# A change to a kernel

A Trainium2 kernel in raw Bass. Each change is traced through the code before it is run; then its result is given, and at the end why.

## The inputs

From the reference program:

~~~python
kernel_name = 'mk_macaron_d2_jaxref_r8_605f00'
~~~

The reference program's inputs, by name, type and shape:

~~~text
L0_attn_X: float32 [16, 512, 128]
L0_attn_W_Q: float32 [8, 128, 16]
L0_attn_W_K: float32 [8, 128, 16]
L0_attn_W_V: float32 [8, 128, 16]
L0_attn_W_G: float32 [128, 128]
L0_attn_W_O: float32 [128, 128]
L0_attn_gn_weight: float32 [128]
L0_attn_gn_bias: float32 [128]
L0_ffn_kernel: float32 [128, 128]
L0_ffn_bias: float32 [128]
L0_ffn_a: float32 [128, 16]
L0_ffn_b: float32 [16, 128]
L1_attn_Wq: float32 [128, 128]
L1_attn_Wk: float32 [128, 128]
L1_attn_Wv: float32 [256, 128]
L1_attn_Wg: float32 [256, 128]
L1_attn_Wo: float32 [128, 256]
L1_attn_gnorm_w: float32 [64]
L1_ffn_w_router: float32 [128]
L1_ffn_W1: float32 [128, 512]
L1_ffn_b1: float32 [512]
L1_ffn_W2: float32 [512, 128]
L1_ffn_b2: float32 [128]
~~~

## The kernel

This version passes the check below. Parts that the changes do not touch are left out, as marked.

~~~python
from contextlib import ExitStack
import numpy as np
import concourse.bass as bass
from concourse import mybir
ALU = mybir.AluOpType
ACT = mybir.ActivationFunctionType
AX = mybir.AxisListType
F32 = mybir.dt.float32
BF16 = mybir.dt.bfloat16
I32 = mybir.dt.int32
P = 128
NB, NT = 16, 4
S = NT * P
G = 2
EPS = 1e-5
H0, E0 = 8, 16
H1, K1, V1 = 4, 32, 64
VF = H1 * V1
FH = 512
NF = FH // P
TOPK = S // 2
REP, ROUNDS = 8, 8
BANK = 512
BK = 96
LN_STEPS = ("stats", "mv", "sq", "ve", "rstd", "xn", "t", "xt")
X0, X1, X2 = 5, 6, 7
class Slot:
    def __init__(self, k, counts, parity, loads=None):
        self.k, self.counts, self.parity = k, counts, parity
        self.loads = loads
    def count(self, d):
        return self.counts[d + 2]
    def batch(self, d):
        return self.k + d
    def buf(self, d):
        return (self.parity + d) % 2
def run_slots(eng, slot, start, loads=False):
    def peeled(k):
        slot(Slot(k, [start + k + d + 1 for d in range(-2, 3)], k % 2, 16 * ((k + 2) // 2 + 1)),
             prepare=k + 1 < NB, score=0 <= k < NB, complete=k >= 1)
# ... lines 41 to 50 left out
def program(nc, x, wq0, wk0, wv0, wg0, wo0, gnw, gnb, kern, bias, fa, fb,
            wq1, wk1, wv1, wg1, wo1, gcol, wr, w1, b1, w2, b2,
            ident_d, tri_d, bd0_d, bd1_d, hm_d, rot0_d, rot1_d, blk_d, rs_d, out):
    with ExitStack() as ctx:
        def sb(name, shape, dt=F32):
            return ctx.enter_context(nc.sbuf_tensor(name, shape, dt))
        def sem(name):
            return ctx.enter_context(nc.semaphore(name))
# ... lines 59 to 90 left out
        x1 = [sb(f"x1_{p}", [P, NT, P]) for p in range(2)]
        gate = [sb(f"gate{p}", [P, NT * VF]) for p in range(2)]
        x2 = sb("x2", [P, NT, P])
        xn = {n: sb(f"xn_{n}", [P, NT, P]) for n in "pc"}
        st6 = {n: sb(f"st6_{n}", [P, NT, 6]) for n in "pc"}
        mv = {n: sb(f"mv_{n}", [P, 5, NT]) for n in "pc"}
        ve = {n: sb(f"ve_{n}", [P, NT]) for n in "pc"}
        rstd = {n: sb(f"rstd_{n}", [P, NT]) for n in "pc"}
        xt = {n: sb(f"xt_{n}", [P, NT, P]) for n in ("p", "c", "r")}
        qkr = sb("qkr", [P, 2, NT, P])
        ra = sb("ra", [P, 2 * S])
# ... lines 102 to 117 left out
        PS = ctx.enter_context(nc.psum_tensor("ps", [P, 8 * BANK], F32))
        def bank(k, a=0, n=BANK):
            return PS[:, k * BANK + a:k * BANK + a + n]
# ... lines 121 to 126 left out
        srep = srep_f.rearrange("p (j b r) -> p j b r", j=NT, b=NB)
        names = [f"{st}_{k}" for st in ("ln_f1", "ln_ret", "ln_f2", "ln_mod") for k in LN_STEPS]
        names += [f"{k}{c}" for k in ("sc", "msk", "h", "act") for c in range(4)]
        names += ["ffn1", "x1", "qk", "v_mm", "vv", "g_mm", "prod", "qkr", "v", "tanh", "gate", "tqk", "qm", "state",
                  "um", "um1", "state_sum", "av0", "av1", "av2", "y", "sq", "var", "gve", "grstd", "yn", "ynw", "ynb",
                  "gy", "tg", "gt", "wo", "x2", "ffn2", "x3", "rprod", "score", "mod", "ystore", "base"]
# ... lines 133 to 135 left out
        def wait(eng, name, count):
            if not isinstance(count, int) or count > 0:
                eng.wait_ge(s[name], count)
        block = ctx.enter_context(nc.Block())
        @block.sync
        def _(sp):
            def load_x(b, p):
                sp.dma_start(xin[p][:], x[bass.ds(b, 1)].rearrange("a (j p) n -> (a p) j n", p=P)) \
                    .then_inc(s[f"x_in{p}"], 16)
            def load(dst, src):
                sp.dma_start(dst, src).then_inc(s["w_load"], 16)
            load_x(0, 0)
            load_x(1, 1)
            with nc.allow_non_contiguous_dma("weights, once"):
# ... lines 150 to 154 left out
                load(brow[0:1, 1, :], b2.rearrange("(a n) -> a n", a=1))
                for n, w in enumerate((wq0, wk0, wv0)):
                    load(w_qkvg[:, n, :].rearrange("p (h e) -> p h e", h=H0), w.rearrange("h p e -> p h e"))
                load(w_qkvg[:, 3, :], wg0)
                load(w_o0[:], wo0)
                load(gnw_b[:], gnw.rearrange("(a n) -> a n", a=1).to_broadcast((P, P)))
                load(gnb_b[:], gnb.rearrange("(a n) -> a n", a=1).to_broadcast((P, P)))
                load(w_qkv1[:, 0:P], wq1)
                load(w_qkv1[:, P:2 * P], wk1)
# ... lines 164 to 178 left out
            def store_x(b):
                sp.dma_start(out[bass.ds(b, 1)].rearrange("a (j p) n -> (a p) j n", p=P),
                             base[:, bass.ds(b * S, S)].rearrange("p (j n) -> p j n", j=NT)).then_inc(s["store"], 16)
# ... lines 182 to 188 left out
        N_LOADS = 30
        @block.tensor
        def _(pe):
            def transpose4(st, src, k, count):
                wait(pe, f"{st}_xn", count)
                for j in range(NT):
                    mm = nc.tensor.transpose(bank(k, j * P, P), src[:, j, :], ident[:])
                mm.then_inc(s[f"{st}_t"], 1)
            def tilewise(out_at, xt_src, w, n, signal=None):
                for j in range(NT):
                    mm = nc.tensor.matmul(out_at(j), xt_src[:, j, :], w, start=True, stop=True,
                                          skip_group_check=True)
                if signal:
                    mm.then_inc(s[signal], 1)
            def ffn(st, src, k, count, signal):
                wait(pe, f"{st}_xt", count)
                nc.tensor.matmul(bank(k), ones_b[:], bias_f[:].rearrange("p j n -> p (j n)"),
                                 start=True, stop=False, skip_group_check=True)
                for j in range(NT):
                    mm = nc.tensor.matmul(bank(k, j * P, P), src[:, j, :], w_ffn[:],
                                          start=False, stop=(j == NT - 1), skip_group_check=True)
                mm.then_inc(s[signal], 1)
            def project_qk(w, signal):
                for q in range(2):
                    for j in range(NT):
                        mm = nc.tensor.matmul(bank(X1 + q, j * P, P), xt["p"][:, j, :], w[q], start=True, stop=True,
                                              skip_group_check=True)
                mm.then_inc(s[signal], 1)
            def transpose_qk(k, count):
                wait(pe, "qkr", count)
                for q in range(2):
                    for j in range(NT):
                        mm = nc.tensor.transpose(bank(k + q, j * P, P), qkr[:, q, j, :], ident[:])
                mm.then_inc(s["tqk"], 1)
            def states(k, width):
                for c in range(NT - 1):
                    mm = nc.tensor.matmul(bank(k, c * width, width), qkr[:, 1, c, :], vv[:, c, 0:width],
                                          start=True, stop=True, skip_group_check=True)
                mm.then_inc(s["state"], 1)
            def scores(c, k, heads):
                for g in range(heads // 4):
                    mm = nc.tensor.matmul(bank(k + g), kt[:, c * P:(c + 1) * P],
                                          qm[:, (c * heads + 4 * g) * P:(c * heads + 4 * g + 4) * P],
                                          start=True, stop=True)
                mm.then_inc(s[f"sc{c}"], 1)
            def attend(a, c, sl, heads):
# ... lines 235 to 242 left out
                for h in range(heads):
                    off = at + (h // 2 * P if a == "b" else 0)
                    mm = nc.tensor.matmul(PS[:, off:off + P], sc[c % 2][:, h * P:(h + 1) * P],
                                          vm[:, (c * heads + h) * P:(c * heads + h + 1) * P],
                                          start=(c == 0 and h == 0), stop=(h == heads - 1),
                                          skip_group_check=True)
                mm.then_inc(s["y"] if c == NT - 1 else s[f"av{c}"], 1)
            def routed_up(f, k):
                nc.tensor.matmul(bank(k), w1_s[:, f, :], xt["r"][:].rearrange("p j n -> p (j n)"),
                                 start=True, stop=True).then_inc(s[f"h{f}"], 1)
            def routed_down(f, count):
                wait(pe, f"act{f}", count)
                if f == 0:
                    nc.tensor.matmul(bank(X0), ones_b[:], bias_2[:].rearrange("p j n -> p (j n)"),
                                     start=True, stop=False, skip_group_check=True)
                for j in range(NT):
                    mm = nc.tensor.matmul(bank(X0, j * P, P), hid[:, f, j * P:(j + 1) * P],
                                          w2_s[:, f, :], start=False, stop=(f == NF - 1 and j == NT - 1),
                                          skip_group_check=True)
                if f == NF - 1:
                    mm.then_inc(s["mod"], 1)
            pe.wait_ge(s["w_load"], 16 * N_LOADS)
            nc.tensor.transpose(PS[0:16, 0:P], fa_s, ident[:]).then_inc(s["w_pe"], 1)
            pe.wait_ge(s["w_act"], 1)
            nc.tensor.matmul(bank(1, 0, P), faT, fb_s, start=True, stop=True).then_inc(s["w_pe"], 1)
            pe.wait_ge(s["w_step"], W_STEPS)
            pe.wait_ge(s["w_pool"], W_POOL)
            def slot_a(sl, prepare, score, complete):
                now, new, old = sl.count(0), sl.count(1), sl.count(-1)
                if score:
                    wait(pe, "qm", now)
                    scores(0, 0, H0)
                if prepare:
                    wait(pe, "ystore", sl.count(-2))
                    transpose4("ln_f1", xn["p"], X0, new)
                if score:
                    wait(pe, "um", now)
                    scores(1, 2, H0)
                if complete:
                    wait(pe, "gy", old)
                    for j in range(NT):
                        mm = nc.tensor.transpose(bank(X1, j * P, P), t2[:, j * P:(j + 1) * P], ident[:])
                    mm.then_inc(s["tg"], 1)
                if prepare:
                    ffn("ln_f1", xt["p"], X2, new, "ffn1")
                if complete:
                    wait(pe, "gt", old)
                    tilewise(lambda j: bank(X0, j * P, P), gt[:, 0, :].rearrange("p (j n) -> p j n", j=NT), w_o0[:],
                             P, "wo")
                if score:
                    attend("a", 0, sl, H0)
                    scores(2, 0, H0)
                    attend("a", 1, sl, H0)
                if prepare:
                    transpose4("ln_ret", xn["p"], X1, new)
                if score:
                    scores(3, 2, H0)
                if complete:
                    transpose4("ln_f2", xn["c"], X2, old)
                if prepare:
                    wait(pe, "ln_ret_xt", new)
                    if complete:
                        wait(pe, "ln_f2_xt", old)
                    project_qk([w_qkvg[:, 0, :], w_qkvg[:, 1, :]], "qk")
                if complete:
                    ffn("ln_f2", xt["c"], X0, old, "ffn2")
                if score:
                    wait(pe, "msk2", now)
                if prepare:
                    for n in range(2):
                        tilewise(lambda j: bank(n, j * P, P), xt["p"], w_qkvg[:, 2 + n, :], P,
                                 "g_mm" if n else "v_mm")
                if score:
                    attend("a", 2, sl, H0)
                    attend("a", 3, sl, H0)
                if prepare:
                    transpose_qk(X1, new)
                    wait(pe, "vv", new)
                    states(2, P)
                if complete:
                    transpose4("ln_mod", xn["c"], X0, old)
                if prepare:
                    wait(pe, "gate", new)
                if complete:
                    wait(pe, "ln_mod_xt", old)
                    for f, k in enumerate((1, 3, 0, 1)):
                        if f == 2 and prepare:
                            wait(pe, "v", new)
                        if f == 3:
                            wait(pe, "act0", old)
                        routed_up(f, k)
                    for f in range(NF):
                        routed_down(f, old)
            def slot_b(sl, prepare, score, complete):
                now, new, old = sl.count(0), sl.count(1), sl.count(-1)
                if score:
                    wait(pe, "qm", now)
                    scores(0, 0, H1)
                    scores(1, 1, H1)
                if prepare:
                    wait(pe, "ystore", sl.count(-2))
                    transpose4("ln_ret", xn["p"], X0, new)
                if complete:
                    wait(pe, "gy", old)
                    if score:
                        wait(pe, "um", now)
                    for k in range(2):
                        for j in range(NT):
                            mm = nc.tensor.transpose(bank(X1 + k, j * P, P),
                                                     t2[:, j * VF + k * P:j * VF + (k + 1) * P], ident[:])
                    mm.then_inc(s["tg"], 1)
                if score:
                    attend("b", 0, sl, H1)
                    scores(2, 2, H1)
                    attend("b", 1, sl, H1)
                if complete:
                    if prepare:
                        wait(pe, "ln_ret_xt", new)
                    else:
                        wait(pe, "ystore", sl.count(-2))
                    wait(pe, "gt", old)
                    for j in range(NT):
                        for k in range(2):
                            mm = nc.tensor.matmul(bank(X0, j * P, P), gt[:, k, j * P:(j + 1) * P], w_o1[:, k, :],
                                                  start=(k == 0), stop=(k == 1), skip_group_check=True)
                    mm.then_inc(s["wo"], 1)
                if prepare:
                    wait(pe, "ln_ret_xt", new)
                    if score and not complete:
                        wait(pe, "um", now)
                    project_qk([w_qkv1[:, 0:P], w_qkv1[:, P:2 * P]], "qk")
                if score:
                    wait(pe, "msk2", now)
                    scores(3, 2, H1)
                if prepare:
                    tilewise(lambda j: bank(j // 2, (j % 2) * VF, VF), xt["p"], w_qkv1[:, 2 * P:], VF, "v_mm")
                if score:
                    attend("b", 2, sl, H1)
                    attend("b", 3, sl, H1)
                if prepare:
                    wait(pe, "prod", new)
                    tilewise(lambda j: bank(X1 + j // 2, (j % 2) * VF, VF), xt["p"], w_g1[:], VF, "g_mm")
                if complete:
                    transpose4("ln_mod", xn["c"], X0, old)
                if prepare:
                    wait(pe, "v", new)
# ... lines 389 to 392 left out
                if prepare:
                    wait(pe, "gate", new)
                if complete:
                    routed_up(1, X1)
                    routed_up(2, X2)
                    wait(pe, "act0", old)
                    routed_up(3, 0)
# ... lines 400 to 411 left out
                    pe.wait_ge(s["k_dve"], n0 + K_HEAD + K_ROUND * r + K_ROUND - 1)
                    nc.tensor.matmul(bank(1, 0, 1), blkb[:], rankb.bitcast(BF16)[:, 0:1],
                                     start=True, stop=True).then_inc(s["k_pe"], 1)
                pe.wait_ge(s["k_dve"], n0 + K_STEPS - 1)
                for j in range(NT):
                    mm = nc.tensor.transpose(bank(0, j * P, P), msk_a[:, j * P:(j + 1) * P], ident[:])
                mm.then_inc(s["k_pe"], 1)
            run_slots(pe, slot_a, 0)
            pe.wait_ge(s["ystore"], NB)
            topk(0)
            pe.wait_ge(s["k_dve"], K_STEPS)
            run_slots(pe, slot_b, NB)
            pe.wait_ge(s["ystore"], 2 * NB)
            topk(K_STEPS)
        @block.scalar
        def _(act):
            def copy_xt(st, dst, k, count):
                wait(act, f"{st}_t", count)
                nc.scalar.copy(dst[:].rearrange("p j n -> p (j n)"), bank(k)).then_inc(s[f"{st}_xt"], 1)
            def hidden(f, k, count):
                wait(act, f"h{f}", count)
                nc.scalar.activation(hid[:, f, :], bank(k), ACT.Gelu_apprx_tanh,
                                     bias=b1_s[:, f:f + 1]).then_inc(s[f"act{f}"], 1)
            def store_y(sl):
                wait(act, "mod", sl.count(-1))
                nc.scalar.copy(yall[:, bass.ds(sl.batch(-1) * S, S)], bank(X0)).then_inc(s["ystore"], 1)
            def masked_q(a, k, h, heads):
                dst = qm[:, 0:NT * heads * P].rearrange("p (j h n) -> p j h n", j=NT, h=heads)[:, :, h, :]
                col = h if a == "a" else H0 + h
                return nc.scalar.activation(dst, bank(k).rearrange("p (j n) -> p j n", j=NT), ACT.Copy,
                                            scale=hm[:, col:col + 1])
            def load(dst, src):
                act.dma_start(dst, src).then_inc(s["w_load"], 16)
            with nc.allow_non_contiguous_dma("weights, once"):
                load(w_o1[:], wo1.rearrange("(k p) n -> p k n", p=P))
                load(gcol_s[:], gcol)
                load(wr_b[:], wr.rearrange("(a n) -> a n", a=1).to_broadcast((P, P)))
                load(w1_s[:].rearrange("p f n -> p (f n)"), w1)
                load(b1_s[:], b1.rearrange("(f p) -> p f", p=P))
                load(w2_s[:], w2.rearrange("(f p) n -> p f n", p=P))
            act.wait_ge(s["w_pool"], 1)
            nc.scalar.activation(gve[:, 0:1], mhalf[:, 0:1], ACT.Gelu_apprx_tanh)
            act.wait_ge(s["w_pe"], 1)
            nc.scalar.copy(faT, PS[0:16, 0:P]).then_inc(s["w_act"], 1)
            act.wait_ge(s["w_load"], 16 * N_LOADS)
            act.wait_ge(s["vm_zero"], 1)
            def slot_a(sl, prepare, score, complete):
                now, new, old = sl.count(0), sl.count(1), sl.count(-1)
                if prepare:
                    copy_xt("ln_f1", xt["p"], X0, new)
                if complete:
                    wait(act, "tg", old)
                    nc.scalar.copy(gt[:, 0, :], bank(X1)).then_inc(s["gt"], 1)
                if prepare:
                    copy_xt("ln_ret", xt["p"], X1, new)
                if complete:
                    copy_xt("ln_f2", xt["c"], X2, old)
                if prepare:
                    wait(act, "v_mm", new)
                    nc.scalar.copy(vv[:, :, 0:P], bank(0).rearrange("p (j n) -> p j n", j=NT)).then_inc(s["vv"], 1)
                    wait(act, "g_mm", new)
                    wait(act, "gate", now)
                    nc.scalar.activation(th[:, 0:S], bank(1), ACT.Tanh, scale=0.5).then_inc(s["tanh"], 1)
                if score:
                    wait(act, "y", now)
                    nc.scalar.activation(sq[:, 0:S], bank(4), ACT.Square).then_inc(s["sq"], 1)
                if prepare:
                    for j in range(NT):
                        blocks = vm[:, j * H0 * P:(j + 1) * H0 * P]
                        dst = bass.AP(blocks.tensor, blocks.offset, [blocks.ap[0], [P + E0, H0], [1, E0]])
                        last = nc.scalar.copy(dst, bank(0, j * P, P).rearrange("p (h e) -> p h e", h=H0))
                    last.then_inc(s["v"], 1)
                if complete:
                    copy_xt("ln_mod", xt["r"], X0, old)
                if prepare:
                    wait(act, "tqk", new)
                    nc.scalar.copy(kt[:], bank(X2))
                    nc.scalar.copy(qt[:], bank(X1))
                    for h in range(2):
                        masked_q("a", X1, h, H0)
                for g in range(4):
                    if complete:
                        hidden(g, (1, 3, 0, 1)[g], old)
                    if prepare:
                        for h in range(2 + g + g // 2, 3 + g + (g + 1) // 2):
                            last = masked_q("a", X1, h, H0)
                        if g == 3:
                            last.then_inc(s["qm"], 1)
                if complete:
                    store_y(sl)
            def slot_b(sl, prepare, score, complete):
                now, new, old = sl.count(0), sl.count(1), sl.count(-1)
                if prepare:
                    copy_xt("ln_ret", xt["p"], X0, new)
                if complete:
                    wait(act, "tg", old)
                    nc.scalar.copy(gt[:].rearrange("p k n -> p (k n)"), PS[:, X1 * BANK:(X2 + 1) * BANK]) \
                        .then_inc(s["gt"], 1)
                if prepare:
                    wait(act, "v_mm", new)
                    nc.scalar.copy(vv[:].rearrange("p j n -> p (j n)"), PS[:, 0:2 * BANK]).then_inc(s["vv"], 1)
                if score:
                    wait(act, "y", now)
                    nc.scalar.activation(sq[:], PS[:, 3 * BANK:5 * BANK], ACT.Square).then_inc(s["sq"], 1)
                if prepare:
                    for j in range(NT):
                        blocks = vm[:, j * H1 * P:(j + 1) * H1 * P]
                        dst = bass.AP(blocks.tensor, blocks.offset, [blocks.ap[0], [2 * P, 2], [P + V1, 2], [1, V1]])
                        last = nc.scalar.copy(dst, bank(j // 2, (j % 2) * VF, VF)
                                              .rearrange("p (a b e) -> p a b e", a=2, b=2))
                    last.then_inc(s["v"], 1)
                if prepare:
                    wait(act, "g_mm", new)
                    wait(act, "gate", now)
                    nc.scalar.activation(th, PS[:, X1 * BANK:(X2 + 1) * BANK], ACT.Tanh, scale=0.5) \
                        .then_inc(s["tanh"], 1)
                if complete:
                    copy_xt("ln_mod", xt["r"], X0, old)
                if prepare:
                    wait(act, "tqk", new)
                    nc.scalar.copy(kt[:], bank(2))
                    nc.scalar.copy(qt[:], bank(1))
                for g in range(4):
                    if prepare:
                        last = masked_q("b", 1, g, H1)
                        if g == 3:
                            last.then_inc(s["qm"], 1)
                    if complete:
                        hidden(g, (0, X1, X2, 0)[g], old)
                if complete:
                    store_y(sl)
            def sigmoid(total):
                act.wait_ge(s["score"], total)
                nc.scalar.activation(wcol[:], scol[:], ACT.Tanh, scale=0.5).then_inc(s["k_act"], 1)
            run_slots(act, slot_a, 0)
            sigmoid(NB)
            act.wait_ge(s["vm_zero"], 2)
            act.wait_ge(s["k_dve"], K_STEPS)
            run_slots(act, slot_b, NB)
# ... lines 551 to 558 left out
        def _(pool):
            def root(st, n, count):
                wait(pool, f"{st}_ve", count)
                nc.gpsimd.tensor_tensor(rstd[n][:], ve[n][:], mhalf[:, 0:NT], ALU.pow).then_inc(s[f"{st}_rstd"], 1)
            def group_root(n, count):
                wait(pool, "gve", count)
                nc.gpsimd.tensor_tensor(grstd[:, 0:n], gve[:, 0:n], mhalf[:, 0:n], ALU.pow) \
                    .then_inc(s["grstd"], 1)
            def sum_states(n, count):
                wait(pool, "um", count)
                nc.gpsimd.tensor_tensor(um[:, 1, 0:n], um[:, 1, 0:n], um[:, 0, 0:n], ALU.add).then_inc(s["um1"], 1)
                wait(pool, "um1", count)
                nc.gpsimd.tensor_tensor(um[:, 2, 0:n], um[:, 2, 0:n], um[:, 1, 0:n], ALU.add) \
                    .then_inc(s["state_sum"], 1)
            def tiles_of(w):
                return w[:].rearrange("p (a n) -> p a n", a=1).to_broadcast((P, NT, P))
            def router_product(st, count):
                wait(pool, f"{st}_xn", count)
                nc.gpsimd.tensor_tensor(rp[:], xn["c"][:], tiles_of(wr_b), ALU.mult).then_inc(s["rprod"], 1)
            nc.gpsimd.memset(mhalf[:], -0.5).then_inc(s["w_pool"], 1)
            nc.gpsimd.memset(ones_b[:], 1.0).then_inc(s["w_pool"], 1)
# ... lines 580 to 585 left out
            def slot_a(sl, prepare, score, complete):
# ... lines 587 to 599 left out
                if complete:
                    root("ln_f2", "c", old)
                    root("ln_mod", "c", old)
                    router_product("ln_mod", old)
                if score:
                    group_root(4 * H0, now)
            def slot_b(sl, prepare, score, complete):
                now, new, old = sl.count(0), sl.count(1), sl.count(-1)
                if prepare:
                    root("ln_ret", "p", new)
                if score:
                    sum_states(VF, now)
                if complete:
                    root("ln_mod", "c", old)
                    router_product("ln_mod", old)
                if score:
                    group_root(4 * H1, now)
# ... lines 617 to 626 left out
        def _(dve):
# ... lines 628 to 644 left out
            def normalise(st, n, src, count):
                wait(dve, f"{st}_rstd", count)
                for j in range(NT):
                    last = nc.vector.tensor_scalar(xn[n][:, j, :], src[:, j, :], mv[n][:, 0, j:j + 1],
                                                   rstd[n][:, j:j + 1], ALU.subtract, ALU.mult)
                last.then_inc(s[f"{st}_xn"], 1)
            def flat(ap):
                return ap.rearrange("p j n -> p (j n)")
            def residual(k, src, dst, done, signal, count):
                wait(dve, done, count)
                nc.vector.tensor_tensor(flat(dst[:]), bank(k), flat(src[:]), ALU.add).then_inc(s[signal], 1)
                wait(dve, signal, count)
            def rotate(count):
                wait(dve, "qk", count)
                qk = PS[:, X1 * BANK:(X2 + 1) * BANK]
                swapped = qk.rearrange("p (m e) -> p m e", e=2)[:, :, ::-1]
                nc.vector.tensor_tensor(ra[:], qk, rot[:, 0], ALU.mult)
                nc.vector.tensor_tensor(rb[:].rearrange("p (m e) -> p m e", e=2), swapped,
                                        rot[:, 1].rearrange("p (m e) -> p m e", e=2), ALU.mult) \
                    .then_inc(s["prod"], 1)
                wait(dve, "prod", count)
                nc.vector.tensor_tensor(qkr[:].rearrange("p q j n -> p (q j n)"), ra[:], rb[:], ALU.add) \
                    .then_inc(s["qkr"], 1)
            def causal(c, k, heads, sl):
                wait(dve, f"sc{c}", sl.count(0))
                if c < 2:
                    wait(dve, "y", sl.count(-1))
                else:
                    wait(dve, f"av{c - 2}", sl.count(0))
                m = tri[:].rearrange("p (a n) -> p a n", a=1).to_broadcast((P, heads, P))
                nc.vector.tensor_tensor(sc[c % 2][:, 0:heads * P].rearrange("p (h n) -> p h n", h=heads),
                                        PS[:, k * BANK:k * BANK + heads * P].rearrange("p (h n) -> p h n", h=heads),
                                        m, ALU.mult).then_inc(s[f"msk{c}"], 1)
            def mask_states(k, width, bd, count):
                wait(dve, "state", count)
                nc.vector.tensor_tensor(um[:, :, 0:width],
                                        PS[:, k * BANK:k * BANK + 3 * width].rearrange("p (c n) -> p c n", c=3),
                                        bd[:].rearrange("p (a n) -> p a n", a=1).to_broadcast((P, 3, width)),
                                        ALU.mult).then_inc(s["um"], 1)
            def keep_base(sl):
                nc.vector.scalar_tensor_tensor(base[:, bass.ds(sl.batch(-1) * S, S)], flat(xn["c"][:]), 0.5,
                                               flat(x2[:]), ALU.mult, ALU.add).then_inc(s["base"], 1)
            def router_sum(sl):
                wait(dve, "rprod", sl.count(-1))
                nc.vector.tensor_reduce(scol[:, bass.ds(sl.batch(-1) * NT, NT)], rp[:], AX.X, ALU.add) \
                    .then_inc(s["score"], 1)
            def head_sums(heads, width, count):
                n = NT * heads
                wait(dve, "sq", count)
                nc.vector.tensor_reduce(gve[:, 0:n], sq[:, 0:n * width].rearrange("p (h e) -> p h e", e=width),
                                        AX.X, ALU.add).then_inc(s["var"], 1)
                wait(dve, "var", count)
                nc.vector.tensor_scalar(gve[:, 0:n], gve[:, 0:n], 1.0 / width, EPS, ALU.mult, ALU.add) \
                    .then_inc(s["gve"], 1)
            def head_norm(k, heads, width, count):
                n = NT * heads
                wait(dve, "grstd", count)
                nc.vector.tensor_tensor(t2[:, 0:n * width].rearrange("p (h e) -> p h e", e=width),
                                        PS[:, k * BANK:k * BANK + n * width].rearrange("p (h e) -> p h e", e=width),
                                        grstd[:, 0:n].rearrange("p (h a) -> p h a", a=1).to_broadcast((P, n, width)),
                                        ALU.mult).then_inc(s["yn"], 1)
            def kept_tiles(sl, d):
                return base[:, bass.ds(sl.batch(d) * S, S)].rearrange("p (j n) -> p j n", j=NT)
            def combine(sl, d, dst, signal):
                for j in range(NT):
                    at = sl.batch(d) * S + j * P
                    last = nc.vector.scalar_tensor_tensor(
                        dst[:, j, :], yall[:, bass.ds(at, P)], wcol[:, bass.ds(sl.batch(d) * NT + j, 1)],
                        base[:, bass.ds(at, P)], ALU.mult, ALU.add)
                last.then_inc(s[signal], 1)
            def ahead(sl):
                return not isinstance(sl.k, int) or sl.k + 2 < NB
            def input_statistics(p, landed, count):
                wait(dve, f"x_in{p}", landed)
                statistics("ln_f1", "p", xin[p], count)
            input_statistics(0, 16, 1)
            steps = [0]
            def step(ins):
                steps[0] += 1
                ins.then_inc(s["w_step"], 1)
                dve.wait_ge(s["w_step"], steps[0])
            dve.wait_ge(s["w_load"], 16 * N_LOADS)
            step(nc.vector.tensor_reduce(amax[:, 0:1], kern_s, AX.X, ALU.max, apply_absolute_value=True))
            dve.wait_ge(s["w_pool"], 4)
            step(nc.vector.tensor_scalar(brow[0:1, 0, :], brow[0:1, 0, :], 0.5, None, ALU.mult))
            for n, dst in enumerate((bias_f, bias_2)):
                src = brow[0:1, n, :]
                for part in range(3):
                    row = dst[32 * part:32 * part + 1, 0, :]
                    step(nc.vector.tensor_copy(row, src))
                    if part < 2:
                        step(nc.vector.tensor_tensor(bres[0:1, n, part, :], src, row, ALU.subtract))
                        src = bres[0:1, n, part, :]
                    for j in range(1, NT):
                        step(nc.vector.tensor_copy(dst[32 * part:32 * part + 1, j, :], row))
            wv = w_qkvg[:, 2, :].rearrange("p (h e) -> p h e", h=H0)
            step(nc.vector.tensor_reduce(vmean[:], wv, AX.X, ALU.add))
            step(nc.vector.tensor_scalar(vmean[:], vmean[:], -1.0 / E0, None, ALU.mult))
            step(nc.vector.tensor_tensor(wv, wv, vmean[:].rearrange("p (h a) -> p h a", a=1)
                                         .to_broadcast((P, H0, E0)), ALU.add))
            step(nc.vector.tensor_scalar(w_o0[:], w_o0[:], 0.5, None, ALU.mult))
            step(nc.vector.tensor_scalar(w_o1[:], w_o1[:], gcol_s[:, 0:1], 0.5, ALU.mult, ALU.mult))
            step(nc.vector.tensor_copy(blkb[:], blk))
            dve.wait_ge(s["w_pool"], 5)
            step(nc.vector.tensor_scalar(amax[:, 2:3], amax[:, 1:2], 1.0 / 7.0, None, ALU.mult))
            step(nc.vector.reciprocal(amax[:, 3:4], amax[:, 2:3]))
            big_round = 1.5 * 2.0 ** 23
            step(nc.vector.tensor_scalar(w_ffn[:], kern_s, amax[:, 3:4], big_round, ALU.mult, ALU.add))
            step(nc.vector.tensor_scalar(w_ffn[:], w_ffn[:], -big_round, 7.0, ALU.add, ALU.min))
            step(nc.vector.tensor_scalar(w_ffn[:], w_ffn[:], -8.0, amax[:, 2:3], ALU.max, ALU.mult))
            dve.wait_ge(s["w_pe"], 2)
            step(nc.vector.tensor_tensor(w_ffn[:], w_ffn[:], bank(1, 0, P), ALU.add))
            step(nc.vector.tensor_scalar(w_ffn[:], w_ffn[:], 0.5, None, ALU.mult))
            assert steps[0] == W_STEPS, steps[0]
            def slot_a(sl, prepare, score, complete):
                now, new, old = sl.count(0), sl.count(1), sl.count(-1)
                xi, x_new, x_old = xin[sl.buf(1)], x1[sl.buf(1)], x1[sl.buf(-1)]
                if complete:
                    head_norm(4, H0, E0, old)
                if prepare:
                    normalise("ln_f1", "p", xi, new)
                if score:
                    causal(0, 0, H0, sl)
                if complete:
                    wait(dve, "ynb", old)
                    nc.vector.tensor_tensor(t2[:, 0:S], t2[:, 0:S], gate[sl.buf(-1)][:, 0:S], ALU.mult) \
                        .then_inc(s["gy"], 1)
                if score:
                    causal(1, 2, H0, sl)
                if complete:
                    residual(X0, x_old, x2, "wo", "x2", old)
                if prepare:
                    residual(X2, xi, x_new, "ffn1", "x1", new)
                    statistics("ln_ret", "p", x_new, new)
                if complete:
                    statistics("ln_f2", "c", x2, old)
                if prepare:
                    normalise("ln_ret", "p", x_new, new)
                if score:
                    causal(2, 0, H0, sl)
                if complete:
                    normalise("ln_f2", "c", x2, old)
                if score:
                    causal(3, 2, H0, sl)
                if complete:
                    residual(X0, x2, x2, "ffn2", "x3", old)
                    statistics("ln_mod", "c", x2, old)
                if prepare:
                    rotate(new)
                if complete:
                    normalise("ln_mod", "c", x2, old)
                if prepare:
                    wait(dve, "tanh", new)
                    nc.vector.scalar_tensor_tensor(gate[sl.buf(1)][:, 0:S], th[:, 0:S], 1.0, bank(1),
                                                   ALU.add, ALU.mult).then_inc(s["gate"], 1)
                if score:
                    head_sums(H0, E0, now)
# ... lines 802 to 810 left out
            def slot_b(sl, prepare, score, complete):
# ... lines 812 to 819 left out
                if complete:
                    residual(X0, kept_tiles(sl, -1), x2, "wo", "x2", old)
                    statistics("ln_mod", "c", x2, old)
                if score:
# ... lines 824 to 828 left out
                if prepare:
                    wait(dve, "tanh", new)
                    nc.vector.scalar_tensor_tensor(gate[sl.buf(1)][:], th, 1.0, PS[:, X1 * BANK:(X2 + 1) * BANK],
                                                   ALU.add, ALU.mult).then_inc(s["gate"], 1)
                if score:
                    head_sums(H1, V1, now)
# ... lines 835 to 844 left out
                if score:
                    head_norm(3, H1, V1, now)
                    wait(dve, "yn", now)
                    nc.vector.tensor_tensor(t2[:], t2[:], gate[sl.buf(0)][:], ALU.mult).then_inc(s["gy"], 1)
                if prepare:
                    mask_states(X1, VF, bd1, new)
            def topk(n0, total, pes, act_done):
                n = [n0]
                def step(ins):
                    n[0] += 1
                    ins.then_inc(s["k_dve"], 1)
                    dve.wait_ge(s["k_dve"], n[0])
                dve.wait_ge(s["score"], total)
                dve.wait_ge(s["ystore"], total)
                step(nc.vector.tensor_copy(srep, scol[:].rearrange("p (b j a) -> p j b a", j=NT, a=1)
                                           .to_broadcast((P, NT, NB, REP))))
                dve.wait_ge(s["k_pe"], pes + 1)
                step(nc.vector.tensor_copy(srow, bank(0)))
                step(nc.vector.tensor_reduce(amax[:, 0:1], srow, AX.X, ALU.max, apply_absolute_value=True))
                step(nc.vector.tensor_scalar(amax[:, 0:1], amax[:, 0:1], 1e-30, None, ALU.max))
                step(nc.vector.tensor_scalar(amax[:, 1:2].bitcast(I32), amax[:, 0:1].bitcast(I32), 0x7f800000, None,
                                             ALU.bitwise_and))
                step(nc.vector.tensor_scalar(amax[:, 1:2], amax[:, 1:2], 2.0, None, ALU.mult))
                step(nc.vector.reciprocal(amax[:, 2:3], amax[:, 1:2]))
                step(nc.vector.tensor_scalar(srow, srow, amax[:, 2:3], None, ALU.mult))
                step(nc.vector.memset(zero, 0.0))
                lo, hi, thr, cnt = amax[:, 0:1], amax[:, 1:2], amax[:, 2:3], amax[:, 3:4]
                step(nc.vector.memset(lo, -1.0))
                assert n[0] - n0 == K_HEAD
                for r in range(ROUNDS):
                    width = 2.0 / REP ** (r + 1)
                    step(nc.vector.tensor_tensor(thr, rs[:, r:r + 1], lo, ALU.add))
                    step(nc.vector.tensor_scalar(msk_a, srow, thr, None, ALU.is_ge, ALU.add, accum_out=cnt))
                    step(nc.vector.tensor_scalar(rankb.bitcast(BF16)[:, 0:1], cnt, float(TOPK), None, ALU.is_ge))
                    dve.wait_ge(s["k_pe"], pes + r + 2)
                    if r == ROUNDS - 1:
                        step(nc.vector.tensor_scalar(hi, bank(1, 0, 1), 1.0, width, ALU.add, ALU.mult))
                        step(nc.vector.tensor_tensor(hi, hi, lo, ALU.add))
                    step(nc.vector.scalar_tensor_tensor(lo, bank(1, 0, 1), width, lo, ALU.mult, ALU.add))
                step(nc.vector.tensor_scalar(msk_a, srow, hi, None, ALU.is_ge, ALU.add, accum_out=cnt))
                step(nc.vector.scalar_tensor_tensor(msk_b, srow, lo, msk_a, ALU.is_ge, ALU.subtract))
                step(nc.vector.tensor_scalar(cnt, cnt, -1.0, float(TOPK), ALU.mult, ALU.add))
                step(nc.vector.tensor_tensor_scan(pre, msk_b, zero, 0.0, ALU.add, ALU.add))
                step(nc.vector.scalar_tensor_tensor(pre, pre, cnt, msk_b, ALU.is_le, ALU.mult))
                step(nc.vector.tensor_tensor(msk_a, msk_a, pre, ALU.add))
                dve.wait_ge(s["k_act"], act_done)
                step(nc.vector.tensor_scalar(wcol[:], wcol[:], 1.0, 0.25, ALU.add, ALU.mult))
                dve.wait_ge(s["k_pe"], pes + ROUNDS + 2)
                w3 = wcol[:].rearrange("p (b j) -> p j b", j=NT)
                m3 = bank(0).rearrange("p (j b r) -> p j b r", j=NT, b=NB)[:, :, :, 0]
                step(nc.vector.tensor_tensor(w3, m3, w3, ALU.mult))
                assert n[0] - n0 == K_STEPS, n[0] - n0
            run_slots(dve, slot_a, 0, loads=True)
            dve.wait_ge(s["base"], NB)
            topk(0, NB, 0, 1)
            dve.wait_ge(s["rot_in"], 16)
            first = Slot(0, [], 0)
            combine(first, 0, kept_tiles(first, 0), "x1")
            dve.wait_ge(s["x1"], NB + 1)
            statistics("ln_ret", "p", kept_tiles(first, 0), NB + 1)
            run_slots(dve, slot_b, NB)
            dve.wait_ge(s["base"], 2 * NB)
            topk(K_STEPS, 2 * NB, ROUNDS + 2, 2)
            with dve.Fori(0, NB // 2) as i:
                even = Slot(i * 2, [], 0)
                combine(even, 0, kept_tiles(even, 0), "out_dve")
W_STEPS = 8 + 1 + 2 * (3 + 2 + 9) + 3 + 3
W_POOL = 5
K_HEAD, K_ROUND = 10, 4
K_STEPS = K_HEAD + ROUNDS * K_ROUND + 2 + 8
def tables():
    f = np.float32
    pos = np.arange(S, dtype=f)
    def lay(t):
        return t.reshape(NT, P, -1).transpose(1, 0, 2)
    def signed(sin):
        out = np.repeat(sin, 2, axis=-1)
        out[..., 0::2] *= -1
        return out
    half = E0 // 2
    vec = ((np.arange(0, E0, 2, dtype=f) + f(0.4 * E0)) / f(1.4 * E0)).astype(np.float64)
    inv = f(1) / (f(10000) ** (np.arange(half, dtype=f) / f(half)))
    ang = (pos[:, None] * inv[None, :]).astype(np.float64)
    gam = (f(1) - np.exp(np.linspace(np.log(1 / 32), np.log(1 / 64), H0).astype(f))).astype(np.float64)
    mid = pos.astype(np.float64) - S / 2
    r0 = np.zeros((2, S, 2, H0, E0))
    for q, sign in ((0, 1.0), (1, -1.0)):
        size = vec[None, None, :] ** (sign * mid[:, None, None] / 64) * gam[None, :, None] ** (sign * mid[:, None, None])
        r0[0, :, q] = np.repeat(np.cos(ang)[:, None, :] * size, 2, axis=-1)
        r0[1, :, q] = signed(np.sin(ang)[:, None, :] * size)
    inv = f(1) / (f(10000) ** (np.arange(0, K1, 2, dtype=f) / f(K1)))
    ang = (pos[:, None] * inv[None, :]).astype(np.float64)
    gam = 1.0 - 2.0 ** (-5.0 - np.arange(H1))
    r1 = np.zeros((2, S, 2, H1, K1))
    for q, sign in ((0, 1.0), (1, -1.0)):
        size = gam[None, :, None] ** (sign * mid[:, None, None]) * (K1 ** -0.5 if q == 0 else 1.0)
        r1[0, :, q] = np.repeat(np.cos(ang)[:, None, :] * size, 2, axis=-1)
        r1[1, :, q] = signed(np.sin(ang)[:, None, :] * size)
    def rot(r):
        return np.stack([lay(r[a, :, q].reshape(S, P)) for a in range(2) for q in range(2)], axis=1).reshape(P, -1).astype(f)
    i = np.arange(P)
    return {
        "ident": np.eye(P, dtype=f),
        "tri": (i[:, None] <= i[None, :]).astype(f),
        "bd0": (i[:, None] // E0 == i[None, :] // E0).astype(f),
        "bd1": (i[:, None] // K1 == np.arange(VF)[None, :] // V1).astype(f),
        "hm": np.concatenate([i[:, None] // E0 == np.arange(H0), i[:, None] // K1 == np.arange(H1)], axis=1).astype(f),
        "rot0": rot(r0), "rot1": rot(r1),
        "blk": (i[:, None] // REP == i[None, :] // REP).astype(f),
        "rs": ((i % REP + 1)[:, None] * 2.0 / REP ** np.arange(1, ROUNDS + 1)[None, :]).astype(f),
    }
def kernel(**inputs):
    import concourse.bacc as _bacc
    from concourse.bass_utils import run_bass_kernel_spmd as _run
    a = {k: np.ascontiguousarray(v) for k, v in inputs.items()}
    def paired(w):
        return np.ascontiguousarray(w.reshape(H1, 2, K1 // 2, P).transpose(3, 0, 2, 1).reshape(P, P))
    arrays = {
        "x": a["L0_attn_X"], "wq0": a["L0_attn_W_Q"], "wk0": a["L0_attn_W_K"], "wv0": a["L0_attn_W_V"],
        "wg0": a["L0_attn_W_G"], "wo0": a["L0_attn_W_O"], "gnw": a["L0_attn_gn_weight"], "gnb": a["L0_attn_gn_bias"],
        "kern": a["L0_ffn_kernel"], "bias": a["L0_ffn_bias"], "fa": a["L0_ffn_a"], "fb": a["L0_ffn_b"],
        "wq1": paired(a["L1_attn_Wq"]), "wk1": paired(a["L1_attn_Wk"]),
        "wv1": np.ascontiguousarray(a["L1_attn_Wv"].T), "wg1": np.ascontiguousarray(a["L1_attn_Wg"].T),
        "wo1": np.ascontiguousarray(a["L1_attn_Wo"].T),
        "gcol": np.ascontiguousarray(np.tile(a["L1_attn_gnorm_w"], P // V1).reshape(P, 1)),
# ... lines 970 to 974 left out
    for name, v in arrays.items():
        maps[f"in_{name}"] = v
        args.append(nc.dram_tensor(f"in_{name}", v.shape, mybir.dt.from_np(v.dtype), kind="ExternalInput").ap())
    args.append(nc.dram_tensor("out_x", a["L0_attn_X"].shape, F32, kind="ExternalOutput").ap())
# ... lines 979 to 982 left out
~~~

## The check

Each version is built for the chip and then run in the instruction-level simulator with its race detector on. The run must end, and the outputs must be finite and agree with the reference within bounds. A version can fail by a data race, a semaphore race, a deadlock, NaN or inf, wrong values, a read of memory that it has not written, or a refusal by the build. The simulator fills memory that was never written with NaN and refuses most reads of bytes that still belong to an earlier tile.

## Change 1, to the kernel above

~~~diff
--- before.py
+++ after.py
@@ -298,11 +298,9 @@
                 if score:
                     scores(3, 2, H0)
                 if complete:
-                    transpose4("ln_f2", xn["c"], X2, old)
+                    transpose4("ln_f2", xn["c"], X0, old)
                 if prepare:
                     wait(pe, "ln_ret_xt", new)
-                    if complete:
-                        wait(pe, "ln_f2_xt", old)
                     project_qk([w_qkvg[:, 0, :], w_qkvg[:, 1, :]], "qk")
                 if complete:
                     ffn("ln_f2", xt["c"], X0, old, "ffn2")
@@ -321,13 +319,16 @@
                     states(2, P)
                 if complete:
                     transpose4("ln_mod", xn["c"], X0, old)
-                if prepare:
+                if prepare and not complete:
+                    wait(pe, "v", new)
                     wait(pe, "gate", new)
                 if complete:
                     wait(pe, "ln_mod_xt", old)
-                    for f, k in enumerate((1, 3, 0, 1)):
+                    for f, k in enumerate((3, 0, 1, 3)):
+                        if f == 1 and prepare:
+                            wait(pe, "v", new)
                         if f == 2 and prepare:
-                            wait(pe, "v", new)
+                            wait(pe, "gate", new)
                         if f == 3:
                             wait(pe, "act0", old)
                         routed_up(f, k)
@@ -465,7 +466,7 @@
                 if prepare:
                     copy_xt("ln_ret", xt["p"], X1, new)
                 if complete:
-                    copy_xt("ln_f2", xt["c"], X2, old)
+                    copy_xt("ln_f2", xt["c"], X0, old)
                 if prepare:
                     wait(act, "v_mm", new)
                     nc.scalar.copy(vv[:, :, 0:P], bank(0).rearrange("p (j n) -> p j n", j=NT)).then_inc(s["vv"], 1)
@@ -491,7 +492,7 @@
                         masked_q("a", X1, h, H0)
                 for g in range(4):
                     if complete:
-                        hidden(g, (1, 3, 0, 1)[g], old)
+                        hidden(g, (3, 0, 1, 3)[g], old)
                     if prepare:
                         for h in range(2 + g + g // 2, 3 + g + (g + 1) // 2):
                             last = masked_q("a", X1, h, H0)
@@ -735,8 +736,8 @@
                     if part < 2:
                         step(nc.vector.tensor_tensor(bres[0:1, n, part, :], src, row, ALU.subtract))
                         src = bres[0:1, n, part, :]
-                    for j in range(1, NT):
-                        step(nc.vector.tensor_copy(dst[32 * part:32 * part + 1, j, :], row))
+                    step(nc.vector.tensor_copy(dst[32 * part:32 * part + 1, 1:NT, :],
+                                               dst[32 * part:32 * part + 1, 0:1, :].to_broadcast((1, NT - 1, P))))
             wv = w_qkvg[:, 2, :].rearrange("p (h e) -> p h e", h=H0)
             step(nc.vector.tensor_reduce(vmean[:], wv, AX.X, ALU.add))
             step(nc.vector.tensor_scalar(vmean[:], vmean[:], -1.0 / E0, None, ALU.mult))
@@ -908,7 +909,7 @@
             with dve.Fori(0, NB // 2) as i:
                 even = Slot(i * 2, [], 0)
                 combine(even, 0, kept_tiles(even, 0), "out_dve")
-W_STEPS = 8 + 1 + 2 * (3 + 2 + 9) + 3 + 3
+W_STEPS = 8 + 1 + 2 * (3 + 2 + 3) + 3 + 3
 W_POOL = 5
 K_HEAD, K_ROUND = 10, 4
 K_STEPS = K_HEAD + ROUNDS * K_ROUND + 2 + 8
~~~

### Trace

**1. The hunks in order.**
- PE `slot_a`: the `ln_f2` transposes move from bank X2 (7) to X0 (5), and `wait(pe, "ln_f2_xt", old)` before `project_qk` goes.
- PE `slot_a` tail: the unconditional `gate` wait for `prepare` becomes `v` plus `gate` only without `complete`. The up-projection banks go from (1,3,0,1) to (3,0,1,3), with `v` before f=1, `gate` before f=2 and `act0` before f=3.
- ACT: `copy_xt("ln_f2", ...)` reads X0.
- ACT: `hidden` reads banks (3,0,1,3).
- DVE setup: three row copies per part become one copy of `[1,3,128]` from a broadcast `[1,1,128]`, in `bias_f` and `bias_2`.
- `W_STEPS`: 9 becomes 3 inside the doubled term.

**2. X0 before the `ln_f2` transposes.** Does DVE still read `wo` from X0 when the transposes land? `transpose4` waits `ln_f2_xn`. DVE runs `residual(X0, x_old, x2, "wo", "x2", old)`, which waits on its own `x2` count, then `statistics("ln_f2")`, then `normalise`, whose last instruction raises `ln_f2_xn`. The read of X0 ended before `x2` was met, so the wait on `ln_f2_xn` carries it. The earlier ACT read of X0 for `ln_f1_xt` was waited for by PE in `ffn("ln_f1")`. In a slot without `prepare`, the older ACT reader is `store_y`; ACT performs the `gt` copy after it, and PE waits `gt` before `wo`.

**3. X0 after the transposes.** `ffn("ln_f2", xt["c"], X0, old, "ffn2")` overwrites the bank that ACT is copying. Its first line is `wait(pe, f"{st}_xt", count)`, and `copy_xt` attaches `ln_f2_xt` to the very copy that reads X0. Reader and writer agree on the bank. The ffn's first matmul has `start=True` over all 512 columns, so transposed values are overwritten and nothing stale is summed.

**4. The removed wait: what does it leave open on X2?** `project_qk` writes banks 6 and 7. Bank 7 now last held ffn1, read by `residual(X2, xi, x_new, "ffn1", "x1", new)`. DVE waits `x1` there, then computes `ln_ret` statistics and `ln_ret_xn`; PE transposes after that, ACT raises `ln_ret_xt`, and PE still waits for `ln_ret_xt` before `project_qk`. Bank 6 held the `ln_ret` transposes, whose only reader raises `ln_ret_xt`. The dropped wait guarded only the old X2 copy, and its duty for `xt["c"]` is met inside `ffn`.

**5. Bank 3 for f=0, middle trip k=5 (`now`=6, `new`=7, `old`=5).** The last writer was `scores(3, 2, H0)`, banks 2 and 3, read by `causal(3, 2, ...)` on DVE. The old order waited for `gate` first; what orders the read now? PE waits `ln_mod_xt` = 5 before f=0. That count comes from ACT after `ln_mod_xn`, raised by a DVE instruction issued after causal(3). The Trainium skill's PSUM page gives VectorE a strict FIFO queue. FIFO start order alone is not completion, but between them DVE executes `residual(... "ffn2" ...)`, a PE-dependent wait, then `wait(dve, "x3", ...)` on its own later result, and further dependent work. The direct consumer is `attend("a", 3)`, which must use the masked `sc`; its wait lines are left out. The same masked-read edge already protects `states(2, P)` on bank 2, after attend 3. `mask_states` with width 128 reads 384 columns, all in bank 2, so it never touches bank 3.

**6. Bank 0 for f=1.** The values of v are in bank 0, read by the `vv` copy and the four `vm` copies. The last raises `v`; PE waits `v` = 7 for f=1. `vv` was waited before `states`. Without `prepare` (k=15), the last reader is causal(2), and PE passed `wait(pe, "msk2", now)`. At k=16 the last reads are the previous slot's hidden copies, which `routed_down` waited for.

**7. Bank 1 for f=2.** Tanh on ACT and the `gate` instruction on DVE read it. DVE waits `tanh` before issuing `gate`, so PE's `gate` = 7 covers both. Without `prepare`, `msk2` covers it as in step 6.

**8. Bank 3 for f=3, and the next slot.** `hidden(0, 3, old)` reads bank 3 and raises `act0`; PE waits `act0` and then writes f=3. The next slot's `scores(1, 2, H0)` writes bank 3 again: is hidden 3 done? `routed_down(3, old)` waits `act3`. Likewise `act1` and `act2` release banks 0 and 1 before `scores(0, 0, H0)`. The two tuples (3,0,1,3) agree element by element.

**9. Slots without `complete`.** k=-1 waits `v` and `gate` = 1; k=0 waits for 2. ACT produces `v` after `tanh` and, with score, after `y`; PE has issued g_mm and attend 3 by then. DVE reaches `gate` after rotate, whose `qk` is already issued. Neither wait stands before its own producer's input. `gate` is still waited for in every preparing slot.

**10. Cycles in the steady slot.** PE at f=1 needs `v`, which ACT issues before `ln_mod_xt`, already met. At f=2 it needs `gate`; DVE needs `tanh`, also earlier on ACT. ACT then waits `h0`, already issued by PE before the `v` wait. `hidden(1)` waits h1 and does not block `gate`. For the earlier change, ACT copies `ln_ret` and then `ln_f2`, needing PE transposes issued ahead of `project_qk`. No loop closes.

**11. The broadcast copy.** Does the source exist, and do source and destination overlap? `step(nc.vector.tensor_copy(row, src))` writes j=0 and DVE waits for it; the new copy reads j=0 and writes j=1..3, disjoint columns. For part 2 the row is written the same way. Start partitions are 0, 32 and 64, with one partition each. The destination is `[1,3,128]`, the source middle step 0 with count 3, and the inner step 1. As written, the outermost non-unit dimensions are 3 and 3. Broadcast of a middle size-1 dimension is the form used by `tiles_of`. The declarations of the bias tensors are left out, but both operands come from one tensor, so the dtypes agree.

**12. The step count.** Reduce 1, brow 1, bias 2·(3+2+3)=16, vmean 3, `w_o0`, `w_o1` and `blkb` 3, amax 2, `w_ffn` rounding 3, final 2: total 31. `W_STEPS` = 8+1+16+3+3 = 31. The assert holds and PE's `w_step` wait is reachable. Pool's setup lines are left out; the pool result needed before `w_pool` 5 follows the first reduce, whose position is unchanged.

**13. Weighing.** No step ended in a fault. The riskiest new access is f=0 into bank 3 without a prior `gate` wait; it is closed by the mask dependency of attend 3 and by `wait(pe, "ln_mod_xt", old)`. The next is `project_qk` into X2, closed by `wait(pe, "ln_ret_xt", new)`. Small doubt remains over left-out wait lines. The forecast is a pass.

Verdict before the run: it passes the check (chance of passing: 90 in 100).

### Result

The version passed the check.

## Why change 1 passed

A near version failed with a data race:

~~~text
PsumBankConflict: PSUM bank conflict (core 0): PE WRITE(ps) and the earlier DVE READ(ps) both use PSUM bank 1, partitions 0-31, and nothing orders them: the earlier instruction is DVE instruction #64 and engine PE is only synchronized with DVE instructions through #63.
[cut]
~~~

From that version to this one:

~~~diff
--- before.py
+++ after.py
@@ -320,4 +320,7 @@
                 if complete:
                     transpose4("ln_mod", xn["c"], X0, old)
+                if prepare and not complete:
+                    wait(pe, "v", new)
+                    wait(pe, "gate", new)
                 if complete:
                     wait(pe, "ln_mod_xt", old)
~~~

The easiest place to break is the early slots k=-1 and k=0, where `prepare` holds and `complete` does not. The `v` and `gate` waits inside the f loop sit under `if complete:`, so these slots never reach them. There DVE reads bank 1 in the `gate` instruction, and the next PE writer of bank 1 is the next slot's `scores(0, 0, H0)`: 8 // 4 = 2 matmuls, into banks 0 and 1. That slot first waits only for `qm`. ACT raises `qm` after its `v` copies of bank 0, but nothing on that path follows the current `gate`: `wait(act, "gate", now)` asks only for the previous count. PE's latest DVE knowledge is `qkr`, from `transpose_qk`, and `gate` is DVE's next instruction at k=-1.

The line that holds is `wait(pe, "gate", new)` under `if prepare and not complete:`. The near version lacks that block. Its message names a PE write against DVE read #64 on bank 1, with PE synchronised only through #63. The likely pair is `gate` as #64 and the `qkr` add as #63, at k=-1. In full slots the wait before f=2 does the same work. The rule comes from the message and from the Trainium skill's PSUM page: guard a bank between engines.

On a chip. No chip run of this version is shown, and a pass in the simulator leaves that open.

The trace in hindsight. The forecast was right, but the deciding guard was treated only in part. Step 9 read the new waits correctly (`gate` = 1 at k=-1, 2 at k=0) and tested them for deadlock. It never asked which write they hold back: the next slot's `scores(0, 0, H0)` into bank 1. Steps 7 and 8 follow bank 1 only in slots with `complete`, and step 13 names bank 3 as the riskiest access instead. Recounted: `W_STEPS` 31, slot counts 6, 7 and 5 at k=5, and the bank tuples all agree. Step 5 rested partly on the left-out lines of `attend`, step 11 on undeclared bias tensors, step 12 on left-out Pool setup; the pass settles these for the checker only.

To carry over. When a wait moves into a conditional branch of a software pipeline, list the prologue slots that skip the branch, and check that each bank read there is still ordered before the next slot's first write to that bank.
